# Layer-0 edge-weight pipeline of the two-layer GNN: masking after the exponential, re-staggered engine steps, and re-routed start-up loads

A Trainium2 kernel in raw Bass, reviewed for correctness before it was run.

## The reference

~~~python
import numpy as np
import jax
import jax.numpy as jnp
def _softmax(x, axis=-1):
    return jax.nn.softmax(x, axis=axis)
def _gelu(x):
    return jax.nn.gelu(x, approximate=True)
def _silu(x):
    return jax.nn.silu(x)
def _sigmoid(x):
    return jax.nn.sigmoid(x)
def _layernorm(x, axis=-1, eps=1e-05):
    m = jnp.mean(x, axis=axis, keepdims=True)
    v = jnp.var(x, axis=axis, keepdims=True)
    return (x - m) / jnp.sqrt(v + eps)
def _scatter_add(tgt, idx, src, axis=0):
    return tgt.at[idx].add(src)
def _segment_sum(src, seg, n):
    return jax.ops.segment_sum(src, seg, n)
kernel_name = 'mk_adj_resnorm_d2_adj_r2_a22813'
def setup_inputs(seed: int=0):
    np.random.seed(seed)
    _w = jnp.asarray
    def _rec_inputs():
        import jax
        import jax.numpy as jnp
        _gk = jax.random.key(seed)
        x = -0.0005963 + 1.001 * jax.random.normal(jax.random.fold_in(_gk, 1), (2048, 256), jnp.float32)
        _a = jax.random.bernoulli(jax.random.fold_in(_gk, 2), 0.00390625, (2048, 2048))
        _af = _a.astype(jnp.float32)
        adj = _af
        return (x, adj)
    x, adj = _rec_inputs()
    def _L0_gnn_setup():
        import jax, jax.numpy as jnp
        import numpy as np
        N = 3072
        D_IN = 256
        D_OUT = 256
        DENSITY = 0.005
        key = jax.random.key(seed)
        ks = jax.random.split(key, 12)
        x = jax.random.normal(ks[0], (N, D_IN), dtype=jnp.float32)
        adj_a = (jax.random.uniform(ks[1], (N, N)) < DENSITY).astype(jnp.float32)
        adj_b = (jax.random.uniform(ks[2], (N, N)) < DENSITY).astype(jnp.float32)
        W_sa = jax.random.normal(ks[3], (D_IN, D_OUT), dtype=jnp.float32) * (1.414 / np.sqrt(D_IN + D_OUT))
        a_sa = jax.random.normal(ks[4], (1, 2 * D_OUT), dtype=jnp.float32) * (1.414 / np.sqrt(1 + 2 * D_OUT))
        stdv = 1.0 / np.sqrt(D_OUT)
        W_gcnb = jax.random.uniform(ks[5], (D_IN, D_OUT), minval=-stdv, maxval=stdv, dtype=jnp.float32)
        b_gcnb = jax.random.uniform(ks[6], (D_OUT,), minval=-stdv, maxval=stdv, dtype=jnp.float32)
        s = 1.0 / np.sqrt(2 * D_IN)
        Wa = jax.random.uniform(ks[7], (1, 2 * D_IN), minval=-s, maxval=s, dtype=jnp.float32)
        ba = jax.random.uniform(ks[8], (1,), minval=-s, maxval=s, dtype=jnp.float32)
        Wb = jax.random.uniform(ks[9], (1, 2 * D_IN), minval=-s, maxval=s, dtype=jnp.float32)
        bb = jax.random.uniform(ks[10], (1,), minval=-s, maxval=s, dtype=jnp.float32)
        return {'x': x, 'adj_a': adj_a, 'adj_b': adj_b, 'W_sa': W_sa, 'a_sa': a_sa, 'W_gcnb': W_gcnb, 'b_gcnb': b_gcnb, 'Wa': Wa, 'ba': ba, 'Wb': Wb, 'bb': bb}
    _L0_gnn_all = _L0_gnn_setup()
    _L0_gnn_in = {k: v for k, v in _L0_gnn_all.items() if k in ('W_sa', 'a_sa', 'W_gcnb', 'b_gcnb', 'Wa', 'ba', 'Wb', 'bb')}
    del _L0_gnn_all
    def _L1_gnn_setup():
        import jax, jax.numpy as jnp
        import numpy as np
        N = 1024
        HID = 256
        H = 8
        key = jax.random.key(seed)
        ks = jax.random.split(key, 8)
        x = jax.random.normal(ks[0], (N, HID), dtype=jnp.float32)
        sp = jax.random.normal(ks[1], (N, N), dtype=jnp.float32)
        zero_mask = jax.random.uniform(ks[2], (N, N)) < 0.2
        spatial_encoding = jnp.where(zero_mask, 0.0, sp)
        edge_encoding = jax.random.normal(ks[3], (N, N), dtype=jnp.float32)
        s = 1.0 / np.sqrt(HID)
        Wq = jax.random.normal(ks[4], (HID, HID * H), dtype=jnp.float32) * s
        Wk = jax.random.normal(ks[5], (HID, HID * H), dtype=jnp.float32) * s
        Wv = jax.random.normal(ks[6], (HID, HID * H), dtype=jnp.float32) * s
        Wout = jax.random.normal(ks[7], (HID * H, HID), dtype=jnp.float32) * (1.0 / np.sqrt(HID * H))
        return {'x': x, 'spatial_encoding': spatial_encoding, 'edge_encoding': edge_encoding, 'Wq': Wq, 'Wk': Wk, 'Wv': Wv, 'Wout': Wout}
    _L1_gnn_all = _L1_gnn_setup()
    _L1_gnn_in = {k: v for k, v in _L1_gnn_all.items() if k in ('Wq', 'Wk', 'Wv', 'Wout')}
    del _L1_gnn_all
    return {'x': x, 'adj': adj, 'L0_gnn_W_sa': _L0_gnn_in['W_sa'], 'L0_gnn_a_sa': _L0_gnn_in['a_sa'], 'L0_gnn_W_gcnb': _L0_gnn_in['W_gcnb'], 'L0_gnn_b_gcnb': _L0_gnn_in['b_gcnb'], 'L0_gnn_Wa': _L0_gnn_in['Wa'], 'L0_gnn_ba': _L0_gnn_in['ba'], 'L0_gnn_Wb': _L0_gnn_in['Wb'], 'L0_gnn_bb': _L0_gnn_in['bb'], 'L1_gnn_Wq': _L1_gnn_in['Wq'], 'L1_gnn_Wk': _L1_gnn_in['Wk'], 'L1_gnn_Wv': _L1_gnn_in['Wv'], 'L1_gnn_Wout': _L1_gnn_in['Wout']}
def reference(x, adj, L0_gnn_W_sa, L0_gnn_a_sa, L0_gnn_W_gcnb, L0_gnn_b_gcnb, L0_gnn_Wa, L0_gnn_ba, L0_gnn_Wb, L0_gnn_bb, L1_gnn_Wq, L1_gnn_Wk, L1_gnn_Wv, L1_gnn_Wout):
    import jax
    import jax.numpy as jnp
    def _L0_gnn_ref(x, adj_a, adj_b, W_sa, a_sa, W_gcnb, b_gcnb, Wa, ba, Wb, bb):
        import jax, jax.numpy as jnp
        import numpy as np
        N = 3072
        D_IN = 256
        D_OUT = 256
        DENSITY = 0.005
        type_sum_a = adj_a @ x
        type_sum_b = adj_b @ x
        attn_a = jax.nn.sigmoid(jnp.concatenate([type_sum_a, x], axis=1) @ Wa.T + ba)
        attn_b = jax.nn.sigmoid(jnp.concatenate([type_sum_b, x], axis=1) @ Wb.T + bb)
        h = x @ W_sa
        Hd = h.shape[1]
        s_left = h @ a_sa[0, :Hd]
        s_right = h @ a_sa[0, Hd:]
        scores = s_left[:, None] + s_right[None, :]
        e = jnp.where(adj_a != 0, jnp.exp(-jax.nn.leaky_relu(scores, 0.01)), 0.0)
        attn = e / (jnp.sum(e, axis=1, keepdims=True) + 1e-05)
        x_a = attn @ h
        x_b = adj_b @ (x @ W_gcnb) + b_gcnb
        return jax.nn.sigmoid(attn_a * x_a + attn_b * x_b)
    def _L1_gnn_ref(x, spatial_encoding, edge_encoding, Wq, Wk, Wv, Wout):
        import jax, jax.numpy as jnp
        import numpy as np
        N = 1024
        HID = 256
        H = 8
        n, d = x.shape
        h = Wq.shape[1] // d
        scale = d ** (-0.5)
        q = (x @ Wq).reshape(h, n, d)
        k = (x @ Wk).reshape(h, n, d)
        v = (x @ Wv).reshape(h, n, d)
        a = jnp.einsum('hnd,hmd->hnm', q, k) * scale
        a = a + spatial_encoding + edge_encoding
        mask = spatial_encoding == 0.0
        a = jnp.where(mask, -1000000.0, a)
        a = jax.nn.softmax(a, axis=-1)
        a = jnp.where(mask, 0.0, a)
        out = jnp.einsum('hnm,hmd->hnd', a, v)
        out = out.transpose(1, 0, 2).reshape(n, h * d)
        return out @ Wout
    x = _layernorm(x + _L0_gnn_ref(x, adj, adj, L0_gnn_W_sa, L0_gnn_a_sa, L0_gnn_W_gcnb, L0_gnn_b_gcnb, L0_gnn_Wa, L0_gnn_ba, L0_gnn_Wb, L0_gnn_bb), axis=-1)
    x = _layernorm(x + _L1_gnn_ref(x, adj, adj, L1_gnn_Wq, L1_gnn_Wk, L1_gnn_Wv, L1_gnn_Wout), axis=-1)
    return x
_drawn_inputs = setup_inputs
def setup_inputs(seed=0):
    import zlib
    import numpy as np
    out = dict(_drawn_inputs(seed))
    spreads = {}
    factors = {'L0_gnn_b_gcnb': 8.0}
    for name, (base, spread) in spreads.items():
        noise = np.random.default_rng([zlib.crc32(name.encode()), seed]).standard_normal(out[name].shape)
        drawn = base * np.exp(spread * noise) if base else spread * noise
        out[name] = jnp.asarray(drawn.astype(out[name].dtype))
    for name, factor in factors.items():
        out[name] = (out[name] * factor).astype(out[name].dtype)
    return out
~~~

## The kernel before

This version passed the check below.

Parts that the change does not touch are left out, as marked.

~~~python
import concourse.bass as bass
from concourse import mybir
from contextlib import ExitStack
P = 128
BANK = 512
BIG = float(2 ** 100)
REF_MASK = -1.0e6
LOWEST = -3.0e38
def gnn_two_layers(nc, x, adj, w_sa, a_sa, w_gcnb, b_gcnb, wa, ba, wb, bb, wq, wk, wv, wout, out):
    f32, f32r = mybir.dt.float32, mybir.dt.float32r
    ALU, ACT, AX = mybir.AluOpType, mybir.ActivationFunctionType, mybir.AxisListType
    N, D = x.shape
    HEADS = wq.shape[1] // D
    C = HEADS
    R = N // C
    KT = D // P
    RC = R // P
    NT = N // P
    QCH = N // BANK
    LN_EPS = 1e-5
    bias_d = nc.dram_tensor("bias_scratch", (NT, P, N), f32, kind="Internal").ap()
    x1_d = nc.dram_tensor("x1_scratch", (P, NT * D), f32, kind="Internal").ap()
    x1t_d = nc.dram_tensor("x1t_scratch", (P, KT, N), f32, kind="Internal").ap()
    whole = ExitStack()
    with whole:
        bank = [whole.enter_context(nc.psum_tensor(f"bank{i}", [P, BANK], f32)) for i in range(8)]
        def keep(name, shape, dt=f32):
            return whole.enter_context(nc.sbuf_tensor(name, shape, dt))
# ... lines 29 to 32 left out
def layer0(nc, g):
    f32, f32r, ALU, ACT = g["f32"], g["f32r"], g["ALU"], g["ACT"]
    N, D, C, RC, KT, NT, QCH = (g[k] for k in ("N", "D", "C", "RC", "KT", "NT", "QCH"))
    bank, ident, masked_count = g["bank"], g["ident"], g["masked_count"]
    GW = D + 2
    HW = D + 1
    RING = 4
    JP = NT // 2
    TURN = 2 * JP
    IB = RC * P
    ADDS = 4
    LINKS = 14
    ctx = ExitStack()
    with ctx:
        def sb(name, shape, dt=f32):
            return ctx.enter_context(nc.sbuf_tensor("l0_" + name, shape, dt))
        def sem(name):
            return ctx.enter_context(nc.semaphore("l0_" + name))
# ... lines 51 to 60 left out
        s_right = sb("s_right", [P, NT])
        s_left = sb("s_left", [P, C, RC, P])
        gate_xi = sb("gate_xi", [P, NT, 2])
        adj_n = [sb(f"adj_n{i}", [P, RC, N]) for i in range(2)]
        at_hi, at_lo = ([sb(f"at_{w}{i}", [P, 2, IB], f32r) for i in range(RING)] for w in ("hi", "lo"))
        et_hi, et_lo = ([sb(f"et_{w}{i}", [P, 2, IB], f32r) for i in range(RING)] for w in ("hi", "lo"))
        off = sb("off", [P, 2, IB])
        z = sb("z", [P, 2, IB])
        edge = [sb(f"edge{i}", [P, 2, IB]) for i in range(2)]
        bias_t = [sb(f"bias_t{i}", [P, C, N // C]) for i in range(RC)]
        count_junk = sb("count_junk", [P, N], mybir.dt.uint8)
        pg, ph = sb("pg", [P, RC, GW]), sb("ph", [P, RC, GW])
        gates = sb("gates", [P, 3, RC, 2])
        den = sb("den", [P, 2, RC])
        mix = sb("mix", [P, 2, RC, D])
# ... lines 76 to 81 left out
        wl_rep = early[:, KT * (GW + HW) + 2 * D:KT * (GW + HW) + 2 * D + KT * P].rearrange("p (k n) -> p k n", k=KT)
        dve_tick, sp_tick = sem("dve_tick"), sem("sp_tick")
        ident_ready, in_x, in_w, in_small = sem("ident_ready"), [sem(f"in_x{i}") for i in range(4)], sem("in_w"), sem("in_small")
        wl_ready, wl_done = sem("wl_ready"), sem("wl_done")
        slot_full, slot_hi, slot_free = sem("slot_full"), sem("slot_hi"), sem("slot_free")
        adj_in = [sem(f"adj_in{i}") for i in range(2)]
        t_full, at_hi_ready, t_free = sem("t_full"), sem("at_hi_ready"), sem("t_free")
        z_ready, leaky_ready, e_ready, et_hi_ready, et_lo_ready = (
            sem("z_ready"), sem("leaky_ready"), sem("e_ready"), sem("et_hi_ready"), sem("et_lo_ready"))
        g_done, h_done = sem("g_done"), sem("h_done")
        pg_copied, ph_copied = sem("pg_copied"), sem("ph_copied")
        mask_ready, counted, bias_added = sem("mask_ready"), sem("counted"), sem("bias_added")
        bias_stored = [sem(f"bias_stored{i}") for i in range(RC)]
        mixed, gate_tanh, mix_tanh, std_ready = sem("mixed"), sem("gate_tanh"), sem("mix_tanh"), sem("std_ready")
        x1_ready, x1t_full, x1t_ready, stored = (sem("x1_ready"), sem("x1t_full"), sem("x1t_ready"), sem("stored"))
        adj_v = g["adj"].rearrange("(rc p c) m -> c p rc m", rc=RC, p=P)
        XT_SLOTS = KT * RC * 2
# ... lines 99 to 101 left out
        SLOTS = GATE0 + 1
# ... lines 103 to 108 left out
        class Turn:
            def __init__(self, kind, it):
                self.kind, self.it = kind, it
            def live(self, back):
                return {"first": back >= 0, "loop": True, "drain": back < 0}[self.kind]
            def step(self, s, lag):
                return s - lag if self.live(s - lag) else None
            def block(self, s, at):
                b, m = divmod(s - at, JP)
                return b if m == 0 and self.live(b) else None
            def n(self, per_step, k):
                return self.it * (per_step * TURN) + k
            def blocks(self, per_block, k):
                return self.it * (per_block * 2) + k
        def turns(eng, body):
# ... lines 124 to 126 left out
            body(Turn("drain", C // 2), JP + 3)
        def wait(eng, s, value):
            if not (isinstance(value, int) and value <= 0):
                eng.wait_ge(s, value)
        block = ctx.enter_context(nc.Block())
        @block.sync
        def _(sp):
            xv = g["x"].rearrange("(rc p c) d -> p rc c d", rc=RC, p=P)
            for i in (0, 2):
                rc, ch = divmod(i, 2)
                sp.dma_start(xn[:, rc, 4 * ch:4 * ch + 4, :], xv[:, rc, 4 * ch:4 * ch + 4, :]).then_inc(in_x[i], 16)
            sp.dma_start(proj[:, :, 0:D], g["w_gcnb"].rearrange("(k p) n -> p k n", p=P)).then_inc(in_w, 16)
            sp.dma_start(proj[:, :, GW:GW + D], g["w_sa"].rearrange("(k p) n -> p k n", p=P)).then_inc(in_w, 16)
            sp.dma_start(adj_n[0][:], adj_v[0]).then_inc(adj_in[0], 16)
            sp.dma_start(adj_n[1][:], adj_v[1]).then_inc(adj_in[1], 16)
            def store(c, tile, rc):
                sp.wait_ge(bias_added, c * (ADDS * RC) + ADDS * (rc + 1))
                sp.sem_inc(sp_tick)
                sp.dma_start(g["bias_d"][tile].rearrange("o p n -> (o p) n"),
                             bias_t[rc][:].rearrange("p c r -> p (c r)")).then_inc(bias_stored[rc], 16)
            with sp.Fori(0, C // 2 - 1) as it:
                for par in range(2):
                    for rc in range(RC):
                        store(it * 2 + par, bass.ds(it * 4 + par * RC + rc, 1), rc)
                    sp.wait_ge(t_full, it * TURN + (par + 1) * JP)
                    sp.sem_inc(sp_tick)
                    sp.dma_start(adj_n[par][:], adj_v[bass.ds(it * 2 + 2 + par, 1)].rearrange(
# ... lines 154 to 164 left out
        @block.gpsimd
        def _(pool):
            nc.gpsimd.memset(ident[:], 0.0).then_inc(ident_ready, 1)
            pool.wait_ge(ident_ready, 1)
            nc.gpsimd.affine_select(out=ident[:], in_=ident[:], compare_op=ALU.not_equal, fill=1.0, base=0,
                                    pattern=[[-1, P]], channel_multiplier=1).then_inc(ident_ready, 1)
            pool.dma_start(a_bc, g["a_sa"].partition_broadcast(P)).then_inc(in_small, 16)
            for i, w in enumerate((g["wa"], g["wb"])):
                col = w.rearrange("o (s k p) -> p s k o", s=2, p=P)
                pool.dma_start(proj[:, :, D + i:D + i + 1], col[:, 0], allow_slow_non_contiguous=True).then_inc(in_small, 16)
                pool.dma_start(gate_x[:, :, i:i + 1], col[:, 1], allow_slow_non_contiguous=True).then_inc(in_small, 16)
            pool.dma_start(b_bc[:], g["b_gcnb"].partition_broadcast(P)).then_inc(in_small, 16)
            for i, b in enumerate((g["ba"], g["bb"])):
                pool.dma_start(gate_b[:, i:i + 1], b.partition_broadcast(P)).then_inc(in_small, 16)
            def body(turn, steps):
                for s in range(steps):
                    if (e := turn.step(s, 1)) is not None:
                        wait(pool, et_hi_ready, turn.n(1, e + 1))
                        wait(pool, h_done, turn.n(1, e + 1 - RING))
                        nc.gpsimd.tensor_tensor(et_lo[e % RING][:], edge[e % 2][:], et_hi[e % RING][:].bitcast(f32),
                                                ALU.subtract).then_inc(et_lo_ready, 1)
                    part, rc = s % ADDS, s // ADDS % RC
                    rc = 1 - rc
                    if (c := turn.block(s, ADDS * (rc + 1) + part)) is not None:
                        wait(pool, counted, turn.blocks(RC, c * RC + rc + 1))
                        cols = slice(C // ADDS * part, C // ADDS * (part + 1))
                        src = adj_n[c % 2][:, rc, :].rearrange("p (r c) -> p c r", c=C)[:, cols, :]
                        nc.gpsimd.tensor_tensor(bias_t[rc][:, cols, :], bias_t[rc][:, cols, :], src, ALU.add).then_inc(bias_added, 1)
            turns(pool, body)
        @block.tensor
        def _(pe):
            pe.wait_ge(ident_ready, 2)
            slot = 0
            def take():
                nonlocal slot
                if slot >= 4:
                    pe.wait_ge(slot_free, slot - 3)
                slot += 1
                return slot_bank[slot - 1]
            for kt, rc, ch in xt_order():
                pe.wait_ge(in_x[2 * rc + ch], 16)
                b = take()
                for i in range(4):
                    last = nc.tensor.transpose(b[:, i * P:(i + 1) * P], xn[:, rc, 4 * ch + i, kt * P:(kt + 1) * P], ident[:])
                last.then_inc(slot_full, 1)
            pe.wait_ge(slot_free, XT_SLOTS)
            pe.wait_ge(in_w, 32)
            pe.wait_ge(in_small, 128)
            pe.wait_ge(wl_ready, 4)
            for j in range(NT):
                for o, w in ((0, GW), (GW, HW)):
# ... lines 216 to 219 left out
                    last.then_inc(slot_full, 1)
            pe.wait_ge(wl_done, KT)
            for q in range(QCH):
                b = take()
# ... lines 224 to 233 left out
            last.then_inc(slot_full, 1)
            pe.wait_ge(slot_free, SLOTS)
            def products(s, acc, t_hi, t_lo, m_hi, m_lo, done):
                jp = s % JP
                for jj in range(2):
# ... lines 239 to 246 left out
            def body(turn, steps):
                for s in range(steps):
                    if (t := turn.step(s, 0)) is not None:
                        par, jp = divmod(t, JP)
                        if jp == 0:
                            pe.wait_ge(adj_in[par], turn.it * 16 + 16)
                        wait(pe, t_free, turn.n(1, t - 3))
                        for jj in range(2):
                            for rc in range(RC):
                                j = 2 * jp + jj
                                last = nc.tensor.transpose(bank[4 + t % 4][:, (jj * RC + rc) * P:(jj * RC + rc + 1) * P],
                                                           adj_n[par][:, rc, j * P:(j + 1) * P], ident[:])
                        last.then_inc(t_full, 1)
                    if (t := turn.step(s, 2)) is not None:
                        wait(pe, t_free, turn.n(1, t + 1))
                        if t % JP == 0:
                            wait(pe, pg_copied, turn.blocks(1, t // JP))
                        products(t, 0, at_hi, at_lo, g_hi, g_lo, g_done)
                    if (t := turn.step(s, 4)) is not None:
                        wait(pe, et_lo_ready, turn.n(1, t + 1))
                        if t % JP == 0:
                            wait(pe, ph_copied, turn.blocks(1, t // JP))
                        products(t, 2, et_hi, et_lo, h_hi, h_lo, h_done)
            turns(pe, body)
            pe.wait_ge(x1_ready, C)
            for n, (kt, rc, ch) in enumerate(xt_order()):
                for i in range(4):
                    last = nc.tensor.transpose(bank[n][:, i * P:(i + 1) * P], xn[:, rc, 4 * ch + i, kt * P:(kt + 1) * P], ident[:])
                last.then_inc(x1t_full, 1)
        @block.scalar
        def _(act):
            xv = g["x"].rearrange("(rc p c) d -> p rc c d", rc=RC, p=P)
            for i in (1, 3):
                rc, ch = divmod(i, 2)
                act.dma_start(xn[:, rc, 4 * ch:4 * ch + 4, :], xv[:, rc, 4 * ch:4 * ch + 4, :]).then_inc(in_x[i], 16)
            for s in range(PROJ0, LEFT0):
                j, which = divmod(s - PROJ0, 2)
                act.wait_ge(slot_full, s + 1)
                if which == 0:
                    nc.scalar.copy(g_hi[:, j, :], slot_bank[s][:, 0:GW]).then_inc(slot_hi, 1)
                else:
                    nc.scalar.copy(h_hi[:, j, 0:D], slot_bank[s][:, 0:D]).then_inc(slot_hi, 1)
            def body(turn, steps):
                def mixed_at(c, k):
                    return turn.blocks(LINKS, c * LINKS + k)
                for s in range(steps):
                    if (t := turn.step(s, 0)) is not None:
                        act.wait_ge(t_full, turn.n(1, t + 1))
                        wait(act, g_done, turn.n(1, t + 1 - RING))
                        nc.scalar.copy(at_hi[t % RING][:], bank[4 + t % 4][:].rearrange("p (j i) -> p j i", j=2)).then_inc(at_hi_ready, 1)
                    if (e := turn.step(s, 1)) is not None:
                        act.wait_ge(leaky_ready, turn.n(1, e + 1))
                        nc.scalar.activation(edge[e % 2][:], edge[e % 2][:], ACT.Exp, scale=-1.0).then_inc(e_ready, 1)
                        act.wait_ge(e_ready, turn.n(1, e + 1))
                        wait(act, h_done, turn.n(1, e + 1 - RING))
                        nc.scalar.copy(et_hi[e % RING][:], edge[e % 2][:]).then_inc(et_hi_ready, 1)
                    for rc, at in ((0, 3), (1, 7)):
                        if (c := turn.block(s, at)) is not None:
                            act.wait_ge(mask_ready, turn.blocks(RC, c * RC + rc + 1))
                            tile = turn.it * (2 * RC) + c * RC + rc
                            nc.scalar.activation(count_junk[:], bias_t[rc][:].rearrange("p c r -> p (c r)"), ACT.Copy, scale=-1.0 / BIG,
                                                 accum_out=masked_count[:, bass.ds(tile, 1)]).then_inc(counted, 1)
                            act.wait_ge(counted, turn.blocks(RC, c * RC + rc + 1))
                    if (c := turn.block(s, 9)) is not None:
                        act.wait_ge(g_done, turn.n(1, (c + 1) * JP))
                        wait(act, mixed, mixed_at(c - 1, 8))
                        nc.scalar.copy(pg[:, 0, :], bank[0][:, 0:GW])
                        nc.scalar.copy(pg[:, 1, :], bank[1][:, 0:GW]).then_inc(pg_copied, 1)
                    if (c := turn.block(s, 11)) is not None:
                        act.wait_ge(h_done, turn.n(1, (c + 1) * JP))
                        nc.scalar.copy(ph[:, 0, :], bank[2][:, 0:GW])
                        nc.scalar.copy(ph[:, 1, :], bank[3][:, 0:GW]).then_inc(ph_copied, 1)
                    if (c := turn.block(s, 13)) is not None:
                        act.wait_ge(mixed, mixed_at(c, 1))
                        nc.scalar.activation(gates[:, 1], gates[:, 0], ACT.Tanh, scale=0.5).then_inc(gate_tanh, 1)
                    if (c := turn.block(s, 15)) is not None:
                        act.wait_ge(mixed, mixed_at(c, 8))
                        nc.scalar.activation(mix[:, 1], mix[:, 0], ACT.Tanh, scale=0.5).then_inc(mix_tanh, 1)
                    if (c := turn.block(s, 17)) is not None:
                        act.wait_ge(mixed, mixed_at(c, 13))
                        nc.scalar.activation(rstd[:, 1, :], rstd[:, 0, :], ACT.Sqrt).then_inc(std_ready, 1)
            turns(act, body)
            for n in range(0, XT_SLOTS, 2):
                act.wait_ge(x1t_full, n + 1)
                nc.scalar.copy(xt_dst(xt, *xt_order()[n]), bank[n][:].rearrange("x (c p) -> x c p", c=4)).then_inc(x1t_ready, 1)
        @block.vector
        def _(dve):
# ... lines 334 to 337 left out
            for s, (kt, rc, ch) in enumerate(xt_order()):
                dve.wait_ge(slot_full, s + 1)
                nc.vector.tensor_copy(xt_dst(xt, kt, rc, ch), slot_bank[s][:].rearrange("x (c p) -> x c p", c=4)).then_inc(slot_free, 1)
            dve.wait_ge(in_w, 32)
            dve.wait_ge(in_small, 128)
            for kt in range(KT):
                for o, dst in ((0, wl[:, kt, :]), (D, proj[:, kt, GW + D:GW + D + 1])):
                    nc.vector.tensor_tensor_reduce(out=junk[:], in0=proj[:, kt, GW:GW + D], in1=a_bc[:, o:o + D], scale=1.0,
                                                   scalar=0.0, op0=ALU.mult, op1=ALU.add, accum_out=dst).then_inc(wl_ready, 1)
                    dve.wait_ge(wl_ready, 2 * kt + (o > 0) + 1)
            for kt in range(KT):
                nc.vector.tensor_scalar(wl_rep[:, kt, :], ones[:], wl[:, kt, :], None, ALU.mult).then_inc(wl_done, 1)
            for s in range(PROJ0, LEFT0):
                j, which = divmod(s - PROJ0, 2)
                dve.wait_ge(slot_hi, s - PROJ0 + 1)
                if which == 0:
                    nc.vector.tensor_tensor(g_lo[:, j, :], slot_bank[s][:, 0:GW], g_hi[:, j, :].bitcast(f32), ALU.subtract).then_inc(slot_free, 1)
                else:
                    nc.vector.tensor_copy(s_right[:, j:j + 1], slot_bank[s][:, D:D + 1])
                    nc.vector.tensor_tensor(h_lo[:, j, 0:D], slot_bank[s][:, 0:D], h_hi[:, j, 0:D].bitcast(f32), ALU.subtract).then_inc(slot_free, 1)
            for q in range(QCH):
                s = LEFT0 + q
# ... lines 360 to 362 left out
                                      slot_bank[s][:].rearrange("x (p c) -> x c p", c=C)).then_inc(slot_free, 1)
            dve.wait_ge(slot_full, SLOTS)
            nc.vector.tensor_tensor(gate_xi[:, :, :], slot_bank[SLOTS - 1][:, 0:2 * NT].rearrange("p (t o) -> p t o", o=2),
                                    gate_b[:].rearrange("p (u o) -> p u o", u=1).broadcast_to((P, NT, 2)), ALU.add).then_inc(slot_free, 1)
            dve.wait_ge(slot_free, SLOTS)
            def body(turn, steps):
                def scores(t):
                    par, jp = divmod(t, JP)
                    r, tr = t % RING, bank[4 + t % 4][:].rearrange("p (j i) -> p j i", j=2)
                    dve.wait_ge(at_hi_ready, turn.n(1, t + 1))
                    nc.vector.tensor_tensor(at_lo[r][:], tr, at_hi[r][:].bitcast(f32), ALU.subtract)
                    wait(dve, z_ready, turn.n(1, t))
                    nc.vector.tensor_scalar(off[:], tr, 0.0, BIG, ALU.is_equal, ALU.mult).then_inc(t_free, 1)
                    dve.wait_ge(t_free, turn.n(1, t + 1))
                    wait(dve, leaky_ready, turn.n(1, t))
                    for jj in range(2):
                        j = 2 * jp + jj
                        row = s_left[:, bass.ds(turn.it * 2 + par, 1)].rearrange("x o r p -> x (o r p)")
                        last = nc.vector.scalar_tensor_tensor(out=z[:, jj, :], in0=row, scalar=s_right[:, j:j + 1],
                                                              in1=off[:, jj, :], op0=ALU.add, op1=ALU.add)
                    last.then_inc(z_ready, 1)
                    dve.wait_ge(z_ready, turn.n(1, t + 1))
                    wait(dve, et_lo_ready, turn.n(1, t - 1))
                    nc.vector.scalar_tensor_tensor(out=edge[t % 2][:], in0=z[:], scalar=0.01, in1=z[:],
                                                   op0=ALU.mult, op1=ALU.max).then_inc(leaky_ready, 1)
                def mask(c, rc):
                    dve.wait_ge(adj_in[c % 2], turn.it * 16 + 16)
                    wait(dve, bias_stored[rc], turn.blocks(16, 16 * c))
                    src = adj_n[c % 2][:, rc, :].rearrange("p (r c) -> p c r", c=C)
                    nc.vector.tensor_scalar(bias_t[rc][:], src, 0.0, -BIG, ALU.is_equal, ALU.mult).then_inc(mask_ready, 1)
                def epilogue(c, part):
                    made = {0: 0, 1: 4, 2: 8, 3: 13}[part]
                    t0 = turn.it * 4 + c * 2
                    def link(ins):
                        nonlocal made
                        made += 1
                        ins.then_inc(mixed, 1)
                        dve.wait_ge(mixed, turn.blocks(LINKS, c * LINKS + made))
                    if part == 0:
                        dve.wait_ge(pg_copied, turn.blocks(1, c + 1))
                        dve.wait_ge(ph_copied, turn.blocks(1, c + 1))
                        link(nc.vector.tensor_tensor(gates[:, 0], pg[:, :, D:D + 2], gate_xi[:, bass.ds(t0, 2), :], ALU.add))
                        link(nc.vector.tensor_tensor(mix[:, 0], pg[:, :, 0:D], b_bc[:].rearrange("p (u d) -> p u d", u=1).broadcast_to((P, RC, D)), ALU.add))
                        link(nc.vector.tensor_scalar(den[:, 0, :].rearrange("p (r o) -> p r o", o=1), ph[:, :, D:D + 1], 1e-5, None, ALU.add))
                        link(nc.vector.reciprocal(den[:, 1, :], den[:, 0, :]))
                    if part == 1:
                        dve.wait_ge(gate_tanh, turn.blocks(1, c + 1))
                        link(nc.vector.tensor_scalar(gates[:, 2], gates[:, 1], 0.5, 0.5, ALU.mult, ALU.add))
                        link(nc.vector.tensor_tensor(gates[:, 0, :, 0:1], gates[:, 2, :, 0:1], den[:, 1, :].rearrange("p (r o) -> p r o", o=1), ALU.mult))
# ... lines 412 to 418 left out
                    if part == 2:
                        dve.wait_ge(mix_tanh, turn.blocks(1, c + 1))
                        link(nc.vector.tensor_scalar(mix[:, 1], mix[:, 1], 0.5, 0.5, ALU.mult, ALU.add))
                        xc = xn[:, :, bass.ds(turn.it * 2 + c, 1), :].rearrange("p r o d -> p r (o d)")
# ... lines 423 to 432 left out
                    if part == 3:
                        dve.wait_ge(std_ready, turn.blocks(1, c + 1))
                        link(nc.vector.reciprocal(rstd[:, 2, :], rstd[:, 1, :]))
                        for rc in range(RC):
                            row = xn[:, rc, bass.ds(turn.it * 2 + c, 1), :].rearrange("p o d -> p (o d)")
                            last = nc.vector.tensor_scalar(row, mix[:, 0, rc, :], moments[:, rc, 0:1], rstd[:, 2, rc:rc + 1],
                                                           ALU.subtract, ALU.mult)
                        last.then_inc(x1_ready, 1)
                        assert made == LINKS
                for s in range(steps):
                    if (t := turn.step(s, 0)) is not None:
                        scores(t)
                    for rc, at in ((0, 2), (1, 6)):
                        if (c := turn.block(s, at)) is not None:
                            mask(c, rc)
                    for part in range(4):
                        if (c := turn.block(s, 12 + 2 * part)) is not None:
                            epilogue(c, part)
            turns(dve, body)
            for n in range(1, XT_SLOTS, 2):
                dve.wait_ge(x1t_full, n + 1)
                nc.vector.tensor_copy(xt_dst(xt, *xt_order()[n]), bank[n][:].rearrange("x (c p) -> x c p", c=4)).then_inc(x1t_ready, 1)
def layer1(nc, g):
    f32, f32r, ALU, ACT, AX = g["f32"], g["f32r"], g["ALU"], g["ACT"], g["AX"]
    N, D, HEADS, C, R, RC, KT, NT = (g[k] for k in ("N", "D", "HEADS", "C", "R", "RC", "KT", "NT"))
    bank, ident, masked_count = g["bank"], g["ident"], g["masked_count"]
    NB = N // BANK
    TPB = BANK // P
    QCH = N // BANK
    CH = D * C // BANK
    PROBS = TPB + 1
    RING = 3
    HALF_SCALE = D ** -0.5 / 2
    PROJ = 2 * CH
    SLOTS_H = 3 * PROJ + NT * QCH + NB * TPB // 2
    SPLITS_H = 3 * CH
    ctx = ExitStack()
    with ctx:
        def sb(name, shape, dt=f32):
            return ctx.enter_context(nc.sbuf_tensor("l1_" + name, shape, dt))
        def sem(name):
            return ctx.enter_context(nc.semaphore("l1_" + name))
# ... lines 475 to 507 left out
        class Walk:
            PER_HEAD = dict(slot=SLOTS_H, proj=3 * PROJ, split=SPLITS_H, used=SPLITS_H, rows=1, head=1, tile=NT, block=NB, pt=NB * NT)
# ... lines 510 to 571 left out
        WEIGHTS = ["k"] * CH + ["q"] * 2 + ["v"] * CH + ["q"] * 2
        CHUNK = list(range(CH)) + [0, 1] + list(range(CH)) + [2, 3]
        src_of = {"k": g["wk"], "q": g["wq"], "v": g["wv"]}
        block = ctx.enter_context(nc.Block())
        @block.gpsimd
        def _(pool):
            def load_w(i, h):
                v = src_of[WEIGHTS[i]].rearrange("(k p) n -> p k n", p=P)
                if h is None:
                    if i >= 2:
                        pool.wait_ge(w_split, i - 1)
                else:
                    pool.wait_ge(w_split, h * SPLITS_H + i - 1)
                    pool.sem_inc(pool_tick)
                pool.dma_start(w_raw[i % 2][:], v[:, :, CHUNK[i] * BANK:(CHUNK[i] + 1) * BANK]).then_inc(w_in[i % 2], 16)
            pool.dma_start(xh_raw[:], g["x1t_d"][:, :, 0:R]).then_inc(x_in, 16)
            load_w(0, None)
            load_w(1, None)
            pool.dma_start(wo_raw[:], g["wout"][0:D, :].rearrange("(k p) n -> p k n", p=P)).then_inc(wo_in, 16)
            for i in range(2, SPLITS_H):
                load_w(i, None)
            with pool.Fori(1, HEADS) as h:
                pool.wait_ge(xh_split, h)
                pool.sem_inc(pool_tick)
                pool.dma_start(xh_raw[:], g["x1t_d"][:, :, bass.ds(h * R, R)]).then_inc(x_in, 16)
                load_w(0, h)
                load_w(1, h)
                pool.wait_ge(wo_split, h)
                pool.sem_inc(pool_tick)
                pool.dma_start(wo_raw[:], g["wout"][bass.ds(h * D, D), :].rearrange("(k p) n -> p k n", p=P)).then_inc(wo_in, 16)
                for i in range(2, SPLITS_H):
                    load_w(i, h)
            pool.wait_ge(xh_split, HEADS)
            pool.dma_start(xh_raw[:], g["x1t_d"][:, :, 0:R]).then_inc(x_in, 16)
            for i in range(2):
                pool.wait_ge(w_split, HEADS * SPLITS_H + i - 1)
                pool.dma_start(w_raw[i][:], src_of["k"].rearrange("(k p) n -> p k n", p=P)[:, :, i * BANK:(i + 1) * BANK]).then_inc(w_in[i], 16)
            pool.wait_ge(x_in, 16 * (HEADS + 1))
        @block.sync
        def _(sp):
# ... lines 612 to 627 left out
        @block.tensor
        def _(pe):
            w = Walk()
            def take():
                if w.it is not None or w.n["slot"] >= 4:
                    pe.wait_ge(slot_free, w.at("slot", -3))
                b = bank[w.n["slot"] % 4]
                w.past("slot")
# ... lines 636 to 640 left out
            class Do:
# ... lines 642 to 647 left out
                def project(self, which, j):
                    if which == "k" and j == 0:
                        w.past("head")
                        pe.wait_ge(xh_split, w.at("head"))
                        self.wo_lag = -1
                    wh, wl = w_hi[w.n["used"] % 2], w_lo[w.n["used"] % 2]
                    w.past("used")
                    pe.wait_ge(w_split, w.at("used"))
                    for i in range(2):
                        b = take()
# ... lines 658 to 668 left out
                    if which == "q":
                        self.q_slot = w.n["slot"]
                def scores(self, nb, t):
                    if t == 0:
                        pe.wait_ge(slot_free, w.at("slot", self.q_slot - w.n["slot"]))
                    for q in range(QCH):
                        if t == 0 and nb > 0 and q == QCH - 1:
# ... lines 676 to 681 left out
                def transposes(self, nb, k):
                    if w.it is not None or w.n["pt"] >= 2:
                        pe.wait_ge(pt_split, w.at("pt", -1))
                    for t in range(TPB):
                        last = nc.tensor.transpose(bank[4 + k % 2][:, t * P:(t + 1) * P],
# ... lines 687 to 689 left out
                def lead(self, nb):
                    w.past("block")
                    pe.wait_ge(probs_ready, w.at("block") * TPB)
                    self.transposes(nb, 0)
                    self.transposes(nb, 1)
                def attend(self, nb):
                    for k in range(NT):
                        if k + 2 < NT:
                            self.transposes(nb, k + 2)
                        behind = min(k + 3, NT)
                        pe.wait_ge(pt_split, w.at("pt", k + 1 - behind))
                        if k == 0 and (w.it is not None or w.n["block"] > 1):
                            pe.wait_ge(ot_split, w.at("block", -1))
                        ph, pl = pt_hi[(nb * NT + k) % RING], pt_lo[(nb * NT + k) % RING]
                        for d in range(KT):
# ... lines 705 to 707 left out
                def project_out(self, nb):
                    pe.wait_ge(ot_split, w.at("block"))
                    pe.wait_ge(wo_split, w.at("head", self.wo_lag))
                    for pair in range(TPB // 2):
                        b = take()
# ... lines 713 to 722 left out
        def _(act):
            w = Walk()
            class Do:
                def split(self):
                    i = w.n["split"]
                    w.past("split")
                    loads = 16 * (i // 2 + 1)
                    act.wait_ge(w_in[i % 2], loads if w.it is None else w.it * (8 * SPLITS_H) + loads)
                    if w.it is not None or w.n["slot"]:
                        act.wait_ge(slot_full, w.at("slot"))
                    nc.scalar.copy(w_hi[i % 2][:], w_raw[i % 2][:]).then_inc(w_hi_ready, 1)
                    self.exponentials_left()
                def rows(self):
                    w.past("rows")
                    act.wait_ge(x_in, 16 * w.at("rows"))
                    if w.it is not None or w.n["slot"]:
                        act.wait_ge(slot_full, w.at("slot"))
                    nc.scalar.copy(xh_hi[:], xh_raw[:]).then_inc(xh_hi_ready, 1)
                def out_weights(self):
                    w.past("head")
                    act.wait_ge(wo_in, 16 * w.at("head"))
                    if w.it is not None:
                        act.wait_ge(slot_full, w.at("slot"))
                    nc.scalar.copy(wo_hi[:], wo_raw[:]).then_inc(wo_hi_ready, 1)
                def project(self, which, j):
                    for i in range(2):
# ... lines 749 to 752 left out
                        if which == "k":
                            nc.scalar.copy(kt_hi[:, i, j * BANK:(j + 1) * BANK], b[:]).then_inc(slot_hi, 1)
                        elif which == "q":
                            nc.scalar.mul(qt_hi[:, i, :], b[:], HALF_SCALE).then_inc(slot_hi, 1)
                        else:
                            dst = v_hi[:, 4 * j:4 * j + 4, :].rearrange("p (c r) d -> p r c d", r=RC)[:, i]
                            nc.scalar.copy(dst, b[:].rearrange("p (c d) -> p c d", c=2)).then_inc(slot_hi, 1)
                pending = None
                late = None
                def exponentials_left(self):
                    if self.late:
                        self.exponentials(*self.late)
                        self.late = None
                def scores(self, nb, t):
                    w.past("slot", QCH)
                    w.past("tile")
# ... lines 769 to 775 left out
                def exponentials(self, nb, t, tile):
                    n = nb * TPB + t
                    p = probs[:, n % PROBS, :]
                    act.wait_ge(scores_ready, tile)
                    nc.scalar.activation(p, p, ACT.Exp, bias=exp_bias[:, n:n + 1], scale=2.0, accum_out=den[:, n:n + 1]).then_inc(probs_ready, 1)
                def transposed(self, nb, k):
                    w.past("pt")
                    act.wait_ge(pt_full, w.at("pt"))
                    if w.it is not None or w.n["pt"] > RING:
                        act.wait_ge(pt_used, w.at("pt", -RING))
                    nc.scalar.copy(pt_hi[(nb * NT + k) % RING][:], bank[4 + k % 2][:]).then_inc(pt_hi_ready, 1)
                def lead(self, nb):
                    w.past("block")
                    self.transposed(nb, 0)
                    self.transposed(nb, 1)
                def attend(self, nb):
# ... lines 792 to 799 left out
                    for d in range(KT):
                        nc.scalar.copy(ot_hi[:, d, :], bank[6 + d][:]).then_inc(ot_hi_ready, 1)
                    cols = slice(nb * TPB, (nb + 1) * TPB)
                    act.wait_ge(capped_ready, w.at("block"))
# ... lines 804 to 944 left out
_INS = ["x", "adj", "L0_gnn_W_sa", "L0_gnn_a_sa", "L0_gnn_W_gcnb", "L0_gnn_b_gcnb", "L0_gnn_Wa", "L0_gnn_ba",
        "L0_gnn_Wb", "L0_gnn_bb", "L1_gnn_Wq", "L1_gnn_Wk", "L1_gnn_Wv", "L1_gnn_Wout"]
def kernel(**inputs):
# ... lines 948 to 953 left out
    for name in _INS:
        a = _np.ascontiguousarray(inputs[name])
        arrays[f"in_{name}_dram"] = a
        args.append(nc.dram_tensor(f"in_{name}_dram", a.shape, _mybir.dt.from_np(a.dtype), kind="ExternalInput").ap())
    args.append(nc.dram_tensor("out_0_dram", (2048, 256), _mybir.dt.float32, kind="ExternalOutput").ap())
# ... lines 959 to 962 left out
~~~

## The change

The change shortens the vector engine's work per step in the layer-0 attention loop. Scores no longer receive a large offset on non-edges before the exponential. They are clamped at `LEAST`, passed through leaky-relu and the exponential, and multiplied by `adj != 0` read from the transposed tile, so scoring no longer has to wait for the transposes. `off` and `z` give way to a four-deep `edge` ring, the lags on GpSimd, ACT and DVE are respaced, and PE and ACT reorder the work within a step. The small parameter loads move from the GpSimd queue to the ACT queue, and the large adjacency loads wait until the parameters have landed.

~~~diff
--- before.py
+++ after.py
@@ -40,8 +40,9 @@
     JP = NT // 2
     TURN = 2 * JP
     IB = RC * P
     ADDS = 4
+    LEAST = -8872.0
     LINKS = 14
     ctx = ExitStack()
     with ctx:
         def sb(name, shape, dt=f32):
@@ -63,11 +64,9 @@
         gate_xi = sb("gate_xi", [P, NT, 2])
         adj_n = [sb(f"adj_n{i}", [P, RC, N]) for i in range(2)]
         at_hi, at_lo = ([sb(f"at_{w}{i}", [P, 2, IB], f32r) for i in range(RING)] for w in ("hi", "lo"))
         et_hi, et_lo = ([sb(f"et_{w}{i}", [P, 2, IB], f32r) for i in range(RING)] for w in ("hi", "lo"))
-        off = sb("off", [P, 2, IB])
-        z = sb("z", [P, 2, IB])
-        edge = [sb(f"edge{i}", [P, 2, IB]) for i in range(2)]
+        edge = [sb(f"edge{i}", [P, 2, IB]) for i in range(RING)]
         bias_t = [sb(f"bias_t{i}", [P, C, N // C]) for i in range(RC)]
         count_junk = sb("count_junk", [P, N], mybir.dt.uint8)
         pg, ph = sb("pg", [P, RC, GW]), sb("ph", [P, RC, GW])
         gates = sb("gates", [P, 3, RC, 2])
@@ -84,11 +83,11 @@
         ident_ready, in_x, in_w, in_small = sem("ident_ready"), [sem(f"in_x{i}") for i in range(4)], sem("in_w"), sem("in_small")
         wl_ready, wl_done = sem("wl_ready"), sem("wl_done")
         slot_full, slot_hi, slot_free = sem("slot_full"), sem("slot_hi"), sem("slot_free")
         adj_in = [sem(f"adj_in{i}") for i in range(2)]
-        t_full, at_hi_ready, t_free = sem("t_full"), sem("at_hi_ready"), sem("t_free")
-        z_ready, leaky_ready, e_ready, et_hi_ready, et_lo_ready = (
-            sem("z_ready"), sem("leaky_ready"), sem("e_ready"), sem("et_hi_ready"), sem("et_lo_ready"))
+        t_full, at_hi_ready, e_masked = sem("t_full"), sem("at_hi_ready"), sem("e_masked")
+        z_ready, leaky_ready, exp_ready, at_lo_ready, et_hi_ready, et_lo_ready = (
+            sem("z_ready"), sem("leaky_ready"), sem("exp_ready"), sem("at_lo_ready"), sem("et_hi_ready"), sem("et_lo_ready"))
         g_done, h_done = sem("g_done"), sem("h_done")
         pg_copied, ph_copied = sem("pg_copied"), sem("ph_copied")
         mask_ready, counted, bias_added = sem("mask_ready"), sem("counted"), sem("bias_added")
         bias_stored = [sem(f"bias_stored{i}") for i in range(RC)]
@@ -136,8 +135,10 @@
                 rc, ch = divmod(i, 2)
                 sp.dma_start(xn[:, rc, 4 * ch:4 * ch + 4, :], xv[:, rc, 4 * ch:4 * ch + 4, :]).then_inc(in_x[i], 16)
             sp.dma_start(proj[:, :, 0:D], g["w_gcnb"].rearrange("(k p) n -> p k n", p=P)).then_inc(in_w, 16)
             sp.dma_start(proj[:, :, GW:GW + D], g["w_sa"].rearrange("(k p) n -> p k n", p=P)).then_inc(in_w, 16)
+            sp.wait_ge(in_w, 32)
+            sp.wait_ge(in_small, 128)
             sp.dma_start(adj_n[0][:], adj_v[0]).then_inc(adj_in[0], 16)
             sp.dma_start(adj_n[1][:], adj_v[1]).then_inc(adj_in[1], 16)
             def store(c, tile, rc):
                 sp.wait_ge(bias_added, c * (ADDS * RC) + ADDS * (rc + 1))
@@ -167,22 +168,14 @@
             nc.gpsimd.memset(ident[:], 0.0).then_inc(ident_ready, 1)
             pool.wait_ge(ident_ready, 1)
             nc.gpsimd.affine_select(out=ident[:], in_=ident[:], compare_op=ALU.not_equal, fill=1.0, base=0,
                                     pattern=[[-1, P]], channel_multiplier=1).then_inc(ident_ready, 1)
-            pool.dma_start(a_bc, g["a_sa"].partition_broadcast(P)).then_inc(in_small, 16)
-            for i, w in enumerate((g["wa"], g["wb"])):
-                col = w.rearrange("o (s k p) -> p s k o", s=2, p=P)
-                pool.dma_start(proj[:, :, D + i:D + i + 1], col[:, 0], allow_slow_non_contiguous=True).then_inc(in_small, 16)
-                pool.dma_start(gate_x[:, :, i:i + 1], col[:, 1], allow_slow_non_contiguous=True).then_inc(in_small, 16)
-            pool.dma_start(b_bc[:], g["b_gcnb"].partition_broadcast(P)).then_inc(in_small, 16)
-            for i, b in enumerate((g["ba"], g["bb"])):
-                pool.dma_start(gate_b[:, i:i + 1], b.partition_broadcast(P)).then_inc(in_small, 16)
             def body(turn, steps):
                 for s in range(steps):
-                    if (e := turn.step(s, 1)) is not None:
+                    if (e := turn.step(s, 2)) is not None:
                         wait(pool, et_hi_ready, turn.n(1, e + 1))
                         wait(pool, h_done, turn.n(1, e + 1 - RING))
-                        nc.gpsimd.tensor_tensor(et_lo[e % RING][:], edge[e % 2][:], et_hi[e % RING][:].bitcast(f32),
+                        nc.gpsimd.tensor_tensor(et_lo[e % RING][:], edge[e % RING][:], et_hi[e % RING][:].bitcast(f32),
                                                 ALU.subtract).then_inc(et_lo_ready, 1)
                     part, rc = s % ADDS, s // ADDS % RC
                     rc = 1 - rc
                     if (c := turn.block(s, ADDS * (rc + 1) + part)) is not None:
@@ -249,25 +242,25 @@
                     if (t := turn.step(s, 0)) is not None:
                         par, jp = divmod(t, JP)
                         if jp == 0:
                             pe.wait_ge(adj_in[par], turn.it * 16 + 16)
-                        wait(pe, t_free, turn.n(1, t - 3))
+                        wait(pe, e_masked, turn.n(1, t - 3))
                         for jj in range(2):
                             for rc in range(RC):
                                 j = 2 * jp + jj
                                 last = nc.tensor.transpose(bank[4 + t % 4][:, (jj * RC + rc) * P:(jj * RC + rc + 1) * P],
                                                            adj_n[par][:, rc, j * P:(j + 1) * P], ident[:])
                         last.then_inc(t_full, 1)
-                    if (t := turn.step(s, 2)) is not None:
-                        wait(pe, t_free, turn.n(1, t + 1))
-                        if t % JP == 0:
-                            wait(pe, pg_copied, turn.blocks(1, t // JP))
-                        products(t, 0, at_hi, at_lo, g_hi, g_lo, g_done)
                     if (t := turn.step(s, 4)) is not None:
                         wait(pe, et_lo_ready, turn.n(1, t + 1))
                         if t % JP == 0:
                             wait(pe, ph_copied, turn.blocks(1, t // JP))
                         products(t, 2, et_hi, et_lo, h_hi, h_lo, h_done)
+                    if (t := turn.step(s, 2)) is not None:
+                        wait(pe, at_lo_ready, turn.n(1, t + 1))
+                        if t % JP == 0:
+                            wait(pe, pg_copied, turn.blocks(1, t // JP))
+                        products(t, 0, at_hi, at_lo, g_hi, g_lo, g_done)
             turns(pe, body)
             pe.wait_ge(x1_ready, C)
             for n, (kt, rc, ch) in enumerate(xt_order()):
                 for i in range(4):
@@ -278,8 +271,16 @@
             xv = g["x"].rearrange("(rc p c) d -> p rc c d", rc=RC, p=P)
             for i in (1, 3):
                 rc, ch = divmod(i, 2)
                 act.dma_start(xn[:, rc, 4 * ch:4 * ch + 4, :], xv[:, rc, 4 * ch:4 * ch + 4, :]).then_inc(in_x[i], 16)
+            act.dma_start(a_bc, g["a_sa"].partition_broadcast(P)).then_inc(in_small, 16)
+            for i, w in enumerate((g["wa"], g["wb"])):
+                col = w.rearrange("o (s k p) -> p s k o", s=2, p=P)
+                act.dma_start(proj[:, :, D + i:D + i + 1], col[:, 0], allow_slow_non_contiguous=True).then_inc(in_small, 16)
+                act.dma_start(gate_x[:, :, i:i + 1], col[:, 1], allow_slow_non_contiguous=True).then_inc(in_small, 16)
+            act.dma_start(b_bc[:], g["b_gcnb"].partition_broadcast(P)).then_inc(in_small, 16)
+            for i, b in enumerate((g["ba"], g["bb"])):
+                act.dma_start(gate_b[:, i:i + 1], b.partition_broadcast(P)).then_inc(in_small, 16)
             for s in range(PROJ0, LEFT0):
                 j, which = divmod(s - PROJ0, 2)
                 act.wait_ge(slot_full, s + 1)
                 if which == 0:
@@ -289,34 +290,35 @@
             def body(turn, steps):
                 def mixed_at(c, k):
                     return turn.blocks(LINKS, c * LINKS + k)
                 for s in range(steps):
+                    if (c := turn.block(s, 10)) is not None:
+                        act.wait_ge(g_done, turn.n(1, (c + 1) * JP))
+                        wait(act, mixed, mixed_at(c - 1, 8))
+                        nc.scalar.copy(pg[:, 0, :], bank[0][:, 0:GW])
+                        nc.scalar.copy(pg[:, 1, :], bank[1][:, 0:GW]).then_inc(pg_copied, 1)
+                    if (c := turn.block(s, 12)) is not None:
+                        act.wait_ge(h_done, turn.n(1, (c + 1) * JP))
+                        nc.scalar.copy(ph[:, 0, :], bank[2][:, 0:GW])
+                        nc.scalar.copy(ph[:, 1, :], bank[3][:, 0:GW]).then_inc(ph_copied, 1)
+                    if (e := turn.step(s, 0)) is not None:
+                        act.wait_ge(leaky_ready, turn.n(1, e + 1))
+                        nc.scalar.activation(edge[e % RING][:], edge[e % RING][:], ACT.Exp, scale=-1.0).then_inc(exp_ready, 1)
                     if (t := turn.step(s, 0)) is not None:
                         act.wait_ge(t_full, turn.n(1, t + 1))
                         wait(act, g_done, turn.n(1, t + 1 - RING))
                         nc.scalar.copy(at_hi[t % RING][:], bank[4 + t % 4][:].rearrange("p (j i) -> p j i", j=2)).then_inc(at_hi_ready, 1)
-                    if (e := turn.step(s, 1)) is not None:
-                        act.wait_ge(leaky_ready, turn.n(1, e + 1))
-                        nc.scalar.activation(edge[e % 2][:], edge[e % 2][:], ACT.Exp, scale=-1.0).then_inc(e_ready, 1)
-                        act.wait_ge(e_ready, turn.n(1, e + 1))
+                    if (e := turn.step(s, 2)) is not None:
+                        act.wait_ge(e_masked, turn.n(1, e + 1))
                         wait(act, h_done, turn.n(1, e + 1 - RING))
-                        nc.scalar.copy(et_hi[e % RING][:], edge[e % 2][:]).then_inc(et_hi_ready, 1)
+                        nc.scalar.copy(et_hi[e % RING][:], edge[e % RING][:]).then_inc(et_hi_ready, 1)
                     for rc, at in ((0, 3), (1, 7)):
                         if (c := turn.block(s, at)) is not None:
                             act.wait_ge(mask_ready, turn.blocks(RC, c * RC + rc + 1))
                             tile = turn.it * (2 * RC) + c * RC + rc
                             nc.scalar.activation(count_junk[:], bias_t[rc][:].rearrange("p c r -> p (c r)"), ACT.Copy, scale=-1.0 / BIG,
                                                  accum_out=masked_count[:, bass.ds(tile, 1)]).then_inc(counted, 1)
                             act.wait_ge(counted, turn.blocks(RC, c * RC + rc + 1))
-                    if (c := turn.block(s, 9)) is not None:
-                        act.wait_ge(g_done, turn.n(1, (c + 1) * JP))
-                        wait(act, mixed, mixed_at(c - 1, 8))
-                        nc.scalar.copy(pg[:, 0, :], bank[0][:, 0:GW])
-                        nc.scalar.copy(pg[:, 1, :], bank[1][:, 0:GW]).then_inc(pg_copied, 1)
-                    if (c := turn.block(s, 11)) is not None:
-                        act.wait_ge(h_done, turn.n(1, (c + 1) * JP))
-                        nc.scalar.copy(ph[:, 0, :], bank[2][:, 0:GW])
-                        nc.scalar.copy(ph[:, 1, :], bank[3][:, 0:GW]).then_inc(ph_copied, 1)
                     if (c := turn.block(s, 13)) is not None:
                         act.wait_ge(mixed, mixed_at(c, 1))
                         nc.scalar.activation(gates[:, 1], gates[:, 0], ACT.Tanh, scale=0.5).then_inc(gate_tanh, 1)
                     if (c := turn.block(s, 15)) is not None:
@@ -365,27 +367,27 @@
             nc.vector.tensor_tensor(gate_xi[:, :, :], slot_bank[SLOTS - 1][:, 0:2 * NT].rearrange("p (t o) -> p t o", o=2),
                                     gate_b[:].rearrange("p (u o) -> p u o", u=1).broadcast_to((P, NT, 2)), ALU.add).then_inc(slot_free, 1)
             dve.wait_ge(slot_free, SLOTS)
             def body(turn, steps):
-                def scores(t):
+                def leaky(t):
                     par, jp = divmod(t, JP)
-                    r, tr = t % RING, bank[4 + t % 4][:].rearrange("p (j i) -> p j i", j=2)
-                    dve.wait_ge(at_hi_ready, turn.n(1, t + 1))
-                    nc.vector.tensor_tensor(at_lo[r][:], tr, at_hi[r][:].bitcast(f32), ALU.subtract)
-                    wait(dve, z_ready, turn.n(1, t))
-                    nc.vector.tensor_scalar(off[:], tr, 0.0, BIG, ALU.is_equal, ALU.mult).then_inc(t_free, 1)
-                    dve.wait_ge(t_free, turn.n(1, t + 1))
-                    wait(dve, leaky_ready, turn.n(1, t))
+                    r = t % RING
+                    wait(dve, et_lo_ready, turn.n(1, t + 1 - RING))
                     for jj in range(2):
                         j = 2 * jp + jj
                         row = s_left[:, bass.ds(turn.it * 2 + par, 1)].rearrange("x o r p -> x (o r p)")
-                        last = nc.vector.scalar_tensor_tensor(out=z[:, jj, :], in0=row, scalar=s_right[:, j:j + 1],
-                                                              in1=off[:, jj, :], op0=ALU.add, op1=ALU.add)
+                        last = nc.vector.tensor_scalar(edge[r][:, jj, :], row, s_right[:, j:j + 1], LEAST, ALU.add, ALU.max)
                     last.then_inc(z_ready, 1)
                     dve.wait_ge(z_ready, turn.n(1, t + 1))
-                    wait(dve, et_lo_ready, turn.n(1, t - 1))
-                    nc.vector.scalar_tensor_tensor(out=edge[t % 2][:], in0=z[:], scalar=0.01, in1=z[:],
+                    nc.vector.scalar_tensor_tensor(out=edge[r][:], in0=edge[r][:], scalar=0.01, in1=edge[r][:],
                                                    op0=ALU.mult, op1=ALU.max).then_inc(leaky_ready, 1)
+                def transposed(t):
+                    r, tr = t % RING, bank[4 + t % 4][:].rearrange("p (j i) -> p j i", j=2)
+                    dve.wait_ge(at_hi_ready, turn.n(1, t + 1))
+                    nc.vector.tensor_tensor(at_lo[r][:], tr, at_hi[r][:].bitcast(f32), ALU.subtract).then_inc(at_lo_ready, 1)
+                    dve.wait_ge(exp_ready, turn.n(1, t + 1))
+                    nc.vector.scalar_tensor_tensor(out=edge[r][:], in0=tr, scalar=0.0, in1=edge[r][:],
+                                                   op0=ALU.not_equal, op1=ALU.mult).then_inc(e_masked, 1)
                 def mask(c, rc):
                     dve.wait_ge(adj_in[c % 2], turn.it * 16 + 16)
                     wait(dve, bias_stored[rc], turn.blocks(16, 16 * c))
                     src = adj_n[c % 2][:, rc, :].rearrange("p (r c) -> p c r", c=C)
@@ -440,9 +442,11 @@
                         last.then_inc(x1_ready, 1)
                         assert made == LINKS
                 for s in range(steps):
                     if (t := turn.step(s, 0)) is not None:
-                        scores(t)
+                        leaky(t)
+                    if (t := turn.step(s, 1)) is not None:
+                        transposed(t)
                     for rc, at in ((0, 2), (1, 6)):
                         if (c := turn.block(s, at)) is not None:
                             mask(c, rc)
                     for part in range(4):
~~~

## The check

The check is the build for the chip, then a run in the instruction-level simulator with its race detector on. The run must end, and the outputs must be finite and agree with the reference within bounds. The ways it can end:

A. it passes
B. a data race: two accesses to the same memory (SBUF, PSUM or DRAM) that nothing orders, a PSUM bank conflict among them
C. a semaphore race: a wait that different increments can meet, or an increment or clear that is not ordered with a wait and can change what the wait sees
D. deadlock or hang: instructions wait on each other for ever, whether the build finds the cycle, the simulator stops, or the run times out
E. NaN or inf turns up in an output or on the way
F. wrong values: finite, but they differ from the reference by more than the check allows
G. a read of memory that was never written or still holds another tile's data, or an access out of bounds
H. the build refuses the kernel: no space, an operand or instruction that the hardware rules do not allow, or a check of the builder such as low-precision accumulation
I. the chip stops the program with an error

## The review, before the run

Constants: C=8, RC=2, JP=8, TURN=16, RING=4. Ring indices agree across turns because 16 is a multiple of 4.

**`edge` ring (most rewritten).** The writers of slot t%4 run in this order:
- DVE clamp and leaky, signalled by `leaky_ready`.
- ACT Exp in place, which waits `leaky_ready` ≥ t+1.
- DVE mask in place, which waits `exp_ready` ≥ t+1.

ACT `et_hi` reads the slot after `e_masked` ≥ t+1, and GpSimd `et_lo` reads it after `et_hi_ready`. Reuse is held by `wait(dve, et_lo_ready, turn.n(1, t + 1 - RING))`. That means `et_lo(t-4)` has finished, and through it every earlier user. Between the two clamp halves and the leaky op stands `dve.wait_ge(z_ready, turn.n(1, t + 1))`. Safe.

**Banks 4–7.** PE rewrites bank 4+t%4 after `e_masked` ≥ t-3, that is after `transposed(t-4)`. That call had waited `at_hi_ready`, so the ACT read is over too. The `at_lo` read comes earlier on the same in-order engine. ACT and DVE never read one bank together, because DVE waits for the copy. This meets the same-bank collision rule on the Trainium skill's PSUM page.

**`at_hi`/`at_lo`.** The products wait `at_lo_ready` ≥ t+1, which implies `at_hi`. ACT overwrites `at_hi` after `g_done` ≥ t-3, and DVE's `at_lo` write inherits that through `at_hi_ready`. Safe.

**`et_hi`/`et_lo`.** Both writers wait `h_done` ≥ e-3, and PE waits `et_lo_ready`. Safe.

**Banks 0–3.** G(8c+8), at PE step 8c+10, waits for the `pg` copy at the head of ACT step 8c+10. That copy needs G(8c+7) from PE step 8c+9. H(8c+8), at step 8c+12, waits for the `ph` copy at the head of ACT step 8c+12, which needs H(8c+7) from step 8c+11. Both close without a cycle. `pg` is overwritten only after `mixed_at(c-1, 8)`, reached at DVE step 8c+6.

**Deadlock.** The remaining waits between engines within one step s are:
- Exp(s) on leaky(s), the first DVE op of the step.
- `at_hi`(s) on T(s), the first PE op.
- `et_lo`(s-2) on `et_hi`(s-2).
- Epilogue part 0 on the `ph` copy, the first ACT op.

Every other wait between engines points to an earlier step. For example, leaky(s) needs `et_lo(s-4)` from GpSimd step s-2, and `et_hi(s-2)` needs the mask from DVE step s-1. Acyclic.

**Turn edges.** Leaky and Exp have lag 0, so `s_left` is indexed only with t in 0..15. In the drain of 11 steps:
- mask at s=0
- `et_hi` and `et_lo` at s=0,1
- G at 0,1 and H at 0..3
- `pg` at 2 and `ph` at 4
- epilogue parts end at 10

Each per-step counter therefore ends at 64.

**Start-up.** ACT issues 1+4+1+2 = 8 small DMAs, giving 128 on `in_small`. SP's waits of 32 and 128 are full totals and depend on nothing SP issues later. The DMA engines page of the Trainium skill says only the full count means landed, and these waits respect that. The transfers are plain 4-byte copies with no cast, so the ACT queue may carry them.

**Space.** `off`, `z` and two `edge` tiles took 8 KiB per partition; four `edge` tiles take 8 KiB.

**Operands.** The mask op has one PSUM input (`tr`) and one SBUF input, within the one-PSUM-input limit. The clamp mixes a [P,1] scalar with an immediate, both fp32. In-place operands coincide exactly.

**Numerics.** -8872 × 0.01 = -88.72, and exp(88.72) ≈ 3.39e38 is below the fp32 maximum, so a masked 0·inf cannot arise. Real scores have a spread of about 1.4, so the clamp never acts. Edge values are unchanged and non-edges become exact zeros.

**Least trust:** the omitted lines. A leftover use of `z`, `off`, `t_free` or `e_ready` there would break the build, and the storage behind `early` is not visible. In the visible code, the in-place three-engine chain on `edge` is the densest spot, and it closes.

Chances: A 88%, B 3%, C 1%, D 3%, E 1%, F 1%, G 1%, H 2%, I 0%.

Forecast: A.

## The result

The version passed the check.

## Which parts matter

Each of these was run through the same check:

- the change without its part at lines 270 to 293 (from `turns(pe, body)`) of the kernel before: deadlocked ("DeadlockException: Deadlock detected! / simulate(): machine quiescent with 35 timeline(s) still parked — deadlock: /   core 0 I-1236: parked on SemWait { wait: SyncWait { sync_type: semaphore, id: 111, ant_name: Some("l0_slot_full"), wait_mode: sem_ge_imm, wait_value: Some(9), wait_reg: None }, receive_overhead_ns: 8 }")

## Why

The full version passes, and one run leaves a part out. The rest is read from the printed lines.

**Start-up loads.** The eight small DMAs, 1 + 4 + 1 + 2, leave the GpSimd block and appear in the ACT block, so `in_small` still reaches 128. The run without lines 270 to 293 keeps the GpSimd deletion and lacks the ACT additions. No printed instruction then increments `in_small`.

In code order, PE transposes `x` into `XT_SLOTS` = 8 slots. It then stands at `pe.wait_ge(in_small, 128)`, ahead of the projections that would give the ninth `slot_full`. ACT issues its `x` loads and stands at `act.wait_ge(slot_full, s + 1)`. ACT waits for PE, and PE waits for loads nobody issues. That matches `wait_value: Some(9)`, if `PROJ0`, on a line left out, equals 8. This is a missing producer, not a cycle.

By the hunk line counts, the range also borders the place of the moved PE products (after line 269) and takes in the place of the moved ACT copies and Exp (after line 292). Whether they were dropped too is not stated. Both run after the stop, so they do not alter this reading.

In the full version ACT issues the eight DMAs before its first `slot_full` wait. Issuing them after that loop would close a real cycle: ACT on PE's ninth slot, PE on `in_small` (not run).

**`edge` ring.** Clamp, leaky, Exp, mask, copy and subtract follow one another through `z_ready`, `leaky_ready`, `exp_ready`, `e_masked` and `et_hi_ready`. Reuse waits on `wait(dve, et_lo_ready, turn.n(1, t + 1 - RING))`, the last reader of step t-4. GpSimd's lag moved to 2 and its index to `e % RING`. Leaving `edge[e % 2]` there would read a slot that a newer step writes (not run).

**Banks 4 to 7.** The mask is now the last reader of `tr`, and in the loop PE refills a bank only after `wait(pe, e_masked, turn.n(1, t - 3))`. Waiting on `at_lo_ready` at the same count would not by itself cover the mask's read, which comes after that increment. What would still order the two is PE's step t-1, whose G products wait for `at_lo` of step t-3, which stands behind that mask on DVE (not run).

**Banks 0 to 3.** G runs at lag 2 and H at lag 4, so a block's last products come at PE steps 8c+9 and 8c+11. The copies stand at the head of ACT steps 8c+10 and 8c+12, and the next block's first products wait for `pg_copied` and `ph_copied` in those same steps. Had the `pg` copy stayed behind ACT's `et_hi` of its step, G would only start later; a cycle would need that copy, or something ahead of it on ACT, to wait on PE work from the new block's first G products onward (not run).

**Turn edges.** Each lag's skipped steps in the first turn reappear in the drain. The latest, epilogue part 3, falls at drain step 10 of 11.

**Numbers.** `LEAST` gives at most exp(88.72), about 3.39e38, which is still finite, so the mask multiplies zero by a finite number. Without a clamp, a strongly negative non-edge score would give infinity times zero. Scores of this size do not need the clamp.

**Not settled.** No run isolates the loop's new lags, the clamp or SP's two added waits. What shares storage with `early` is on lines left out, so whether SP's waits are needed for correctness is open.

## On a chip

No chip run is shown. The Trainium skill's ScalarE activation page measures `exp` as up to 165 ULP off over inputs in [1,2) and gives no measurement close to the overflow limit, so the margin at an argument of 88.72 is open on silicon; by the score sizes in the code the clamp should not be reached with these inputs.

## The review in hindsight

The forecast was right. The deciding step was tracing each wait to an earlier step or to an earlier operation of the same step, together with the ring reuse count through `et_lo(t-4)`.

The count "1+4+1+2 = 8 small DMAs, giving 128 on `in_small`" is the one the left-out run bears on: without those increments the program stops before the loop.

One small gap remains. The review said that SP's waits "depend on nothing SP issues later", but it did not check the same for ACT, which now issues the loads and also waits on PE. The printed order closes this, since the eight DMAs stand above `act.wait_ge(slot_full, s + 1)`. The place named as least trusted, the left-out lines, caused no failure.

## What to carry to other kernels

When loads move from one engine's queue to another, recount the semaphore over all issuers and check that the new issuer starts them before its first wait on anything that depends on them. In the left-out run, with the old issuer gone and the new one missing, the one parked wait that the message prints is on a different semaphore, `l0_slot_full`. So follow a parked wait back to its producer before blaming the semaphore it names.
